# A change to a kernel

A Trainium2 kernel in raw Bass. Each change is traced through the code before it is run; then its result is given, and at the end why.

## The inputs

From the reference program:

~~~python
kernel_name = 'mk_perceiver_d1_seqx_r2_18a80c'
~~~

The reference program's inputs, by name, type and shape:

~~~text
x: float32 [4, 128, 512]
ctx_768: float32 [4, 2048, 384]
L0_xattn_Wq: float32 [512, 512]
L0_xattn_bq: float32 [512]
L0_xattn_Wk: float32 [384, 512]
L0_xattn_bk: float32 [512]
L0_xattn_Wv: float32 [384, 512]
L0_xattn_bv: float32 [512]
L0_attn_W_dq: float32 [512, 128]
L0_attn_W_uq: float32 [128, 512]
L0_attn_q_ln_g: float32 [128]
L0_attn_q_ln_b: float32 [128]
L0_attn_W_dkv: float32 [512, 128]
L0_attn_W_ukv: float32 [128, 1024]
L0_attn_kv_ln_g: float32 [128]
L0_attn_kv_ln_b: float32 [128]
L0_attn_W_o: float32 [512, 512]
L0_ffn_gate_w: float32 [16, 512]
L0_ffn_bias_e: float32 [16]
L0_ffn_up_w: float32 [16, 256, 512]
L0_ffn_down_w: float32 [16, 512, 256]
L0_ffn_shared_up: float32 [1024, 512]
L0_ffn_shared_down: float32 [512, 1024]
~~~

## The kernel

This version passes the check below. Parts that the changes do not touch are left out, as marked.

~~~python
from contextlib import ExitStack
import math
import numpy as np
import concourse.bass as bass
from concourse import mybir
P = 128
F32 = mybir.dt.float32
F32R = mybir.dt.float32r
U8 = mybir.dt.uint8
I32 = mybir.dt.int32
ALU = mybir.AluOpType
ACT = mybir.ActivationFunctionType
AX = mybir.AxisListType
SHARED_BLOCKS = 4
def layer_program(nc, x, ctx_in, ctxT_in, wqT, wkT, wv, wd, wu, woT, experts, bq, bk, bv, gate, bias_e,
                  gammas_betas, out):
    NB, S, D = x.shape
# ... lines 18 to 28 left out
    NX = experts.shape[0]
    NE = gate.shape[2]
    NSH = NX - NE
    IC = 2
    HALF = DC * IC * P
    T = NB * S
    GROUPS, PER, TOP_GROUPS, TOP_K, ROUTED_SCALE = 4, 4, 2, 4, 2.5
# ... lines 36 to 38 left out
    MORE = T // SLOT - 1
    NS = (T * TOP_K + NE * (SLOT - 1)) // SLOT
    NG = -(-NS // NQ)
    GS = NE // NQ
    ND = NQ * (NG - GS)
    NK = TOP_K * NB
    XSCALE = float(D) ** -0.5
    HSCALE = float(DH) ** -0.5
    RING, RING_T = 3, 4
    NW = 5
    W_V, W_D, W_O = range(2, NW)
    TDB = TD + 2
    assert S == P and HALF == IC * D and NE == GROUPS * PER and wd.shape[2] == 2 * P
    assert NB == 4 and HT == 4 and ROWS == 4 and NCH == KT == 4 and NSH == SHARED_BLOCKS
    with ExitStack() as es:
        def sb(name, shape, dt=F32):
            return es.enter_context(nc.sbuf_tensor(name, shape, dt))
        def at(name, shape, offset, dt=F32):
            return nc.alloc_sbuf_tensor_at(name, shape, dt, offset=offset)
        def f32(ap):
            return ap.bitcast(F32)
        def sem(name):
            return es.enter_context(nc.semaphore(name))
        ident = sb("ident", [P, P])
        upper = sb("upper", [P, P])
        lowest = sb("lowest", [P, 1])
        mhalf = sb("mhalf", [P, 2])
        earlier = sb("earlier", [P, NE, NE])
        ones = sb("ones", [P, 1])
# ... lines 68 to 75 stand in the diff
        bias4 = sb("bias4", [P, TC + 1])
        gate_s = sb("gate_s", [P, DC, NE])
        gate_at = -(-nc.sbuf_base // 32) * 32
        gate_h = sb("gate_h", [P, DC, NE], F32R)
        gate_l = sb("gate_l", [P, DC, NE], F32R)
        bias_s = sb("bias_s", [P, NE])
        gb_s = sb("gb_s", [P, 2, 2])
        res = sb("res", [P, NB, D])
        xn_at = -(-nc.sbuf_base // 32) * 32
        xn = sb("xn", [P, 2, D])
        xT_at = -(-nc.sbuf_base // 32) * 32
        xT_h = sb("xT_h", [P, DC, T], F32R)
        xT_l = sb("xT_l", [P, DC, T], F32R)
        raw_at = -(-nc.sbuf_base // 32) * 32
        raw = sb("raw", [P, 2, 2 * HALF])
        qk_s_at = -(-nc.sbuf_base // 32) * 32
        qk_s = sb("qk_s", [P, 2, D])
        v_s = sb("v_s", [P, 2, D])
        hw_at = -(-nc.sbuf_base // 32) * 32
        hw = sb("hw", [P, 2, HEADS // ROWS * P])
        odd_at = -(-nc.sbuf_base // 32) * 32
        sb("odd_space", [P, 2 * HT * P])
        bv_s = at("bv_s", [P, D], odd_at)
        hwT_odd = at("hwT_odd", [P, 2, HT * P], odd_at)
# ... lines 100 to 124 left out
        RING_B, S_B, QK_B, WV_B, CT_B, W_B = ((RING + RING_T) * KT * TD * 4, 2 * NKEY * 4, 2 * TC * T * 4, 2 * TC * D * 4,
                                              4 * TC * CHUNK * 4, 4 * HALF * 4)
        EXPERT_B = 2 * HALF * 4
        ring_at = -(-nc.sbuf_base // 32) * 32
        sb("arena", [P, (RING_B + S_B + QK_B + WV_B + CT_B + 2 * W_B) // 4])
        s_at = ring_at + RING_B
# ... lines 131 to 136 left out
        def wx_place(e):
            return wx_at + e * EXPERT_B
        ring = at("ring", [P, RING, KT, TD], ring_at)
        ring_T = at("ring_T", [P, RING_T, TC, CHUNK], ring_at + RING * KT * TD * 4)
# ... lines 141 to 143 left out
        qk_h = at("qk_h", [P, TC, T], qk_at, F32R)
        qk_l = at("qk_l", [P, TC, T], qk_at + TC * T * 4, F32R)
# ... lines 146 to 156 left out
        onorm = at("onorm", [P, TD], uw_at + 4 * 3 * HALF)
        cqn = at("cqn", [P, 2 * P], uw_at + 4 * (3 * HALF + TD))
        oT_h, oT_l = DW[:, 2 * HALF:2 * HALF + TD], DW[:, 2 * HALF + TD:2 * HALF + 2 * TD]
        aT_first = DW[:, 2 * HALF + 2 * TD:3 * HALF + 2 * TD].rearrange("p (i t) -> p i t", i=2)
        aT_last = at("aT_last", [P, 2, HT * P], qk_at + 8192, F32R)
        wd_h, wd_l = DW[:, 0:HALF], DW[:, HALF:2 * HALF]
        def hwT(u):
            even = hwT_first if u < NB * ROWS // 2 else hwT_last
            return (even, hwT_odd)[u % 2][:, u % ROWS // 2, :]
        def aT(b, i):
            return (aT_first if b < NB // 2 else aT_last)[:, i, :]
        u_w = [[UW[:, (2 * p + i) * HALF:(2 * p + i + 1) * HALF] for i in range(2)] for p in range(2)]
        uw2 = [at(f"uw2_{i}", [P, 2, HALF], wx_place((3, 6)[i]), F32R) for i in range(2)]
        d_w = [at(f"d_w{e}", [P, 2, HALF], wx_place((8, 15, 14)[e]), F32R) for e in range(NSH - 1)]
        act = at("act", [P, 2, IC, T], ring_at)
        gh = at("gh", [P, 2, IC, T], wx_place(9), F32R)
        gl = at("gl", [P, 2, IC, T], wx_place(5), F32R)
        gh2 = at("gh2", [P, 2, IC, T], hw_at, F32R)
        gl2 = at("gl2", [P, 2, IC, T], qk_s_at, F32R)
        def u_part(e, i):
            return u_w[e][i] if e < 2 else uw2[e - 2][:, i, :]
        def d_part(e, i):
            return d_w[e][:, i, :]
# ... lines 180 to 186 stand in the diff
        hsT = at("hsT", [P, 2, IC * P], raw_at + (NXS + 3) * D * 4)
        ys = at("ys", [P, NYS, D], qk_s_at)
# ... lines 189 to 203 stand in the diff
        s_cw = at("s_cw", [P, NG], hnb_at)
        from_row = at("from_row", [P, NG], hnb_at + LINE, I32)
        to_row = at("to_row", [P, NG], hden_at, I32)
        slot_expert = at("slot_expert", [P, ND], gate_at, I32)
        group_row = at("group_row", [P, NG], hrd_at)
        spare_row = at("spare_row", [P, NG], hrd_at + LINE)
        entry_no = at("entry_no", [P, TOP_K, NB], hrd_at + 2 * LINE)
        after = [qk_at + QK_B]
        def small(name, shape, dt=F32):
            o = after[0]
            after[0] += -(-math.prod(shape[1:]) // 8) * 32
            assert after[0] <= wx_place(8)
            return at(name, shape, o, dt)
        r_exp = small("r_exp", [P, NB, NE])
        r_sel = small("r_sel", [P, NB, NE])
        r_pos = small("r_pos", [P, NB, NE])
        r_is = small("r_is", [P, TOP_K, NB * NE])
        r_one, r_sco, r_sc, r_msk, r_rank = (small(f"r_{n}", [P, NB, NE]) for n in ("one", "sco", "sc", "msk", "rank"))
        r_w, r_cw = r_one, r_sc
        r_gs, r_gr, r_gm = (small(f"r_{n}", [P, NB, GROUPS]) for n in ("gs", "gr", "gm"))
        r_sum = small("r_sum", [P, NB])
        r_nt, r_base, r_end, r_from, r_back = (small(f"r_{n}", [P, NE]) for n in ("nt", "base", "end", "from", "back"))
        pos4, row4, group4, cw4 = (small(n, [P, NK]) for n in ("pos4", "row4", "group4", "cw4"))
# ... lines 227 to 237 left out
        r_at = at("r_at", [P, TOP_K, NB * NE], raw_at + 12288)
        r_more = at("r_more", [P, NE, MORE], raw_at + 13312)
        r_ended = at("r_ended", [P, ND, NE], raw_at + 12288)
        x_rows = nc.dram_tensor("x_rows", (T, D), F32, kind="Internal").ap()
        y_rows = nc.dram_tensor("y_rows", (T * TOP_K + NG * P, D), F32, kind="Internal").ap()
        bank = [es.enter_context(nc.psum_tensor(f"bank{i}", [P, 512], F32)) for i in range(8)]
        x_in, small_in = [sem(f"x_in{b}") for b in range(NB)], sem("small_in")
        raw_in = [sem("raw_in0"), sem("raw_in1")]
        ctx_at = [sem(f"ctx_in{i}") for i in range(RING)]
        ctxT_at = [sem(f"ctxT_in{i}") for i in range(RING_T)]
        consts, numbers = sem("consts"), sem("numbers")
        w_hi, w_lo = sem("w_hi"), sem("w_lo")
        wqk_in, bqk_in = [sem(f"wqk_in{h}") for h in range(DC)], sem("bqk_in")
        wq_hi, wk_hi, wq_lo_ok, wk_lo_ok, bk_ok = (sem(n) for n in ("wq_hi", "wk_hi", "wq_lo_ok", "wk_lo_ok", "bk_ok"))
        m_mm, mhi_ok, mlo_ok, row_mm, row_ok, bias_mm, bias_ok = (sem(n) for n in (
            "m_mm", "mhi_ok", "mlo_ok", "row_mm", "row_ok", "bias_mm", "bias_ok"))
        LO_V, LO_D, LO_O = 1, 2, 3
        u_hi, u_lo, d_hi, d_lo = sem("u_hi"), sem("u_lo"), sem("d_hi"), sem("d_lo")
        var_ok, rstd_ok, xn_ok, xT_mm, xhi_ok, xlo_ok = (sem(n) for n in ("var_ok", "rstd_ok", "xn_ok", "xT_mm", "xhi_ok", "xlo_ok"))
        small_ok, wu_in = sem("small_ok"), sem("wu_in")
        bv_ok = sem("bv_ok")
        qk_mm, qkhi_ok, qklo_ok, c_mm, c_ok = (sem(n) for n in ("qk_mm", "qkhi_ok", "qklo_ok", "c_mm", "c_ok"))
        cThi_ok, cTlo_ok, s_mm, s_ok, xnb_ok, w_ok, wT_mm, wT_ok, o_mm, o_ok = (sem(n) for n in (
            "cThi_ok", "cTlo_ok", "s_mm", "s_ok", "xnb_ok", "w_ok", "wT_mm", "wT_ok", "o_mm", "o_ok"))
        oT_mm, oThi_ok, oTlo_ok, att_mm, down_mm, var2_ok, rstd2_ok, cqn_ok, cqT_mm, cf_ok = (sem(n) for n in (
            "oT_mm", "oThi_ok", "oTlo_ok", "att_mm", "down_mm", "var2_ok", "rstd2_ok", "cqn_ok", "cqT_mm", "cf_ok"))
        qkv_mm, qkv_ok, hs_mm, hnb_ok, exp_ok, hrd_ok, hw_ok, hwT_mm, hwT_ok, a_mm, ahi_ok, alo_ok, wo_mm, x2_ok = (sem(n) for n in (
            "qkv_mm", "qkv_ok", "hs_mm", "hnb_ok", "exp_ok", "hrd_ok", "hw_ok", "hwT_mm", "hwT_ok", "a_mm", "ahi_ok", "alo_ok", "wo_mm", "x2_ok"))
        lg_mm, rexp_ok, sel_ok, cnt_mm, cnt_ok, ent_ok, ent_mm, idx_ok = (sem(n) for n in (
            "lg_mm", "rexp_ok", "sel_ok", "cnt_mm", "cnt_ok", "ent_ok", "ent_mm", "idx_ok"))
        up_mm, relu_ok, sq_ok, g_ok, acc_mm, base_ok, y_out = (sem(n) for n in (
            "up_mm", "relu_ok", "sq_ok", "g_ok", "acc_mm", "base_ok", "y_out"))
        y_ok = [sem(f"y_ok{b}") for b in range(NB)]
        rows_out = [sem(f"rows_out{b}") for b in range(NB)]
# ... lines 272 to 284 stand in the diff
        def tok(b):
            return slice(b * S, (b + 1) * S)
        LAG = 5
        POST = NCH - 1 + LAG + 1
        U_STEP = POST + 4
        UNITS = NB * ROWS
        WO_STEP = U_STEP + ROWS - 1 + 3
        STEPS = WO_STEP + NCH * (NB - 1) + 3
        B_S, B_W, B_O, B_POST, B_A = 2, 3, 4, 5, 7
        B_ACC, B_UP = (1, B_O, B_A, B_S), ((B_POST, 0), (6, B_W))
        def rows_bank(b):
            return 1 if b < NB // 2 else B_S
        FIRST = 2
        HT_TOK = T // 2
        UP_SPLIT, DOWN_SPLIT = (25, 26), (28, 30)
        UP_STEP = ((26, 27), (28, 28))
        DOWN_STEP = ((30, 31), (31, 32))
        B_XT, B_H, B_HT, B_Y = (0, B_POST), (6, B_W), (1, B_O), (B_A, B_S)
        def half_bank(e, h):
            return B_UP[e][0] if h else B_POST
        def half(h):
            return slice(h * HT_TOK, (h + 1) * HT_TOK)
        def s_bank(g):
            return (B_S, 1)[g % 2]
# ... lines 309 to 318 left out
        norm_no = {(kind, b): NB + i for i, (_, kind, b) in enumerate(order)}
# ... lines 320 to 328 left out
        def _(sp):
            for h in range(DC):
                sp.dma_start(res[:, h, :], x[h]).then_inc(x_in[h], 16)
# ... lines 332 to 371 left out
            def load_expert(e):
                n = 2 * HALF if e < NSH - 1 else HALF
                sp.dma_start(raw[:, e % 2, 0:n], experts[e, :, 0:n]).then_inc(raw_in[e % 2], 16)
# ... lines 375 to 377 left out
            def load_routed(e):
                o = e * 2 * HALF
                sp.dma_start(WX[:, o:o + 2 * HALF], experts[NSH + e]).then_inc(wx_in[e // NQ], 16)
            sp.wait_ge(o_mm, G)
            for e in (0, 1, 2, 4):
                load_routed(e)
            for e in range(FIRST):
                sp.wait_ge(u_lo, e + 1)
                sp.wait_ge(d_lo, e + 1)
                load_expert(e + FIRST)
            sp.wait_ge(wo_mm, NB)
            load_routed(10)
            load_routed(11)
            sp.wait_ge(up_mm, 2 * FIRST)
            load_routed(12)
            load_routed(13)
            sp.wait_ge(up_mm, IC * FIRST + IC)
            load_routed(3)
            sp.wait_ge(up_mm, IC * NSH)
            load_routed(6)
            sp.wait_ge(idx_ok, 1)
            load_routed(7)
            sp.wait_ge(acc_mm, FIRST)
            for e in (5, 9, 8, 15):
# ... lines 402 to 416 stand in the diff
            sp.wait_ge(y_out, 16 * NB)
        @block.gpsimd
        def _(pool):
            nc.gpsimd.memset(ident[:], 0.0).then_inc(pool_link, 1)
            nc.gpsimd.memset(upper[:], 0.0).then_inc(pool_link, 1)
            nc.gpsimd.memset(earlier[:], 1.0).then_inc(pool_link, 1)
            nc.gpsimd.memset(lowest[:], -3.4e38).then_inc(consts, 1)
            nc.gpsimd.memset(mhalf[:], -0.5).then_inc(consts, 1)
            nc.gpsimd.memset(ones[:], 1.0)
            pool.wait_ge(pool_link, 3)
            nc.gpsimd.affine_select(out=ident[:], in_=ident[:], compare_op=ALU.not_equal, fill=1.0, base=0,
                                    pattern=[[-1, P]], channel_multiplier=1).then_inc(consts, 1)
            nc.gpsimd.affine_select(out=upper[:], in_=upper[:], compare_op=ALU.is_ge, fill=1.0, base=0,
                                    pattern=[[-1, P]], channel_multiplier=1).then_inc(consts, 1)
            nc.gpsimd.affine_select(out=earlier[:], in_=earlier[:], compare_op=ALU.is_gt, fill=0.0, base=0,
                                    pattern=[[1, NE], [-1, NE]], channel_multiplier=0).then_inc(consts, 1)
            pool.wait_ge(consts, 5)
            def numbers_of(dst, pattern, base=0, by_partition=0):
                return nc.gpsimd.iota(dst[:], pattern, base=base, channel_multiplier=by_partition, allow_small_or_imprecise_dtypes=True)
            numbers_of(own_row, [[SLOT, NE]])
            numbers_of(filled, [[SLOT, MORE]], SLOT)
            numbers_of(place_no, [[1, TOP_K]]).then_inc(numbers, 1)
            def inverse_root(n):
# ... lines 440 to 446 left out
            for step in range(1, STEPS):
# ... lines 448 to 458 left out
                if (b := batch_at(step, WO_STEP)) is not None:
# ... lines 460 to 462 left out
                    nc.gpsimd.dma_start(x_rows[tok(b), :], xn[:, n % 2, :]).then_inc(rows_out[b], 16)
            pool.wait_ge(o_mm, G)
            numbers_of(token_no, [[1, T]])
            numbers_of(row_no, [[1, P]])
            numbers_of(group_row, [[P, NG]])
            numbers_of(spare_row, [[P, NG]], T * TOP_K + 1, 1)
            numbers_of(entry_no, [[1, TOP_K], [TOP_K * P, NB]], 1, TOP_K).then_inc(numbers, 1)
            pool.wait_ge(u_hi, NSH)
            nc.gpsimd.tensor_tensor(u_part(NSH - 1, 1), raw[:, 1, 0:HALF], f32(u_part(NSH - 1, 0)), ALU.subtract).then_inc(u_lo_pool, 1)
            def gather_rows(s):
                if s >= NXS:
                    pool.wait_ge(xsT_mm, s - NXS + 1)
                nc.gpsimd.indirect_dma_start(
                    out=xs[:, s % NXS, :], out_offset=None, in_=x_rows,
                    in_offset=bass.IndirectOffsetOnAxis(ap=from_row[:, s:s + 1], axis=0),
                ).then_inc(xs_in[s % NXS], 16)
            def scatter_rows(s):
                pool.wait_ge(ys_ok, s + 1)
                nc.gpsimd.indirect_dma_start(
                    out=y_rows, out_offset=bass.IndirectOffsetOnAxis(ap=to_row[:, s:s + 1], axis=0),
                    in_=ys[:, s % NYS, :], in_offset=None,
                ).then_inc(ys_out[s % NYS], 16)
# ... lines 485 to 488 left out
            for s in range(NXS):
# ... lines 490 to 492 left out
            for s in range(NG - NL, NG):
                nc.gpsimd.indirect_dma_start(
                    out=y_rows, out_offset=bass.IndirectOffsetOnAxis(ap=to_row[:, s:s + 1], axis=0),
                    in_=zeros[:], in_offset=None,
                ).then_inc(zeros_out, 16)
            for s in range(NXS, NG + NXS - 1):
                if s < NG:
                    gather_rows(s)
                if s - NXS - 3 >= 0:
                    scatter_rows(s - NXS - 3)
            for s in range(NG - 4, NG - NL):
                scatter_rows(s)
        @block.scalar
        def _(act_e):
# ... lines 507 to 515 left out
            def rows_hi(n, b, src):
                act_e.wait_ge(xT_mm, n + 1)
                copy(xT_h[:, :, tok(b)], src[:, :].rearrange("p (c t) -> p c t", c=DC)).then_inc(xhi_ok, 1)
# ... lines 519 to 524 left out
            def squares(e):
                for m in range(IC):
                    a = act[:, e % 2, m, :]
                    act_e.wait_ge(up_mm, IC * e + m + 1)
                    act_e.wait_ge(g_ok, FIRST + e % 2 + 1)
                    nc.scalar.activation(a, bank[B_UP[e % 2][m]][:], ACT.Relu).then_inc(relu_ok, 1)
                    act_e.wait_ge(relu_ok, IC * e + m + 1)
                    if e == NSH - 1:
                        nc.scalar.activation(act3[:, m, :], a, ACT.Square).then_inc(sq_ok, 1)
                    else:
                        nc.scalar.activation(inner(gh, gh2, e, m), a, ACT.Square)
                        nc.scalar.activation(a, a, ACT.Square).then_inc(sq_ok, 1)
            def squares_half(e, h):
                k = FIRST * h + e + 1
# ... lines 539 to 543 left out
                nc.scalar.activation(a, a, ACT.Square).then_inc(sq_ok, 1)
# ... lines 545 to 570 left out
            for step in range(1, STEPS):
                if (b := batch_at(step, WO_STEP)) is not None:
                    act_e.wait_ge(a_mm, b + 1)
                    copy(aT(b, 0), bank[B_A][:]).then_inc(ahi_ok, 1)
                    if b == NB - 1:
                        for e in range(FIRST, NSH):
                            up_hi(e)
                            if e < NSH - 1:
# ... lines 579 to 617 left out
                for e in range(FIRST):
# ... lines 619 to 652 left out
            for e in range(FIRST):
                squares_half(e, 1)
            for e in range(FIRST, NSH):
                squares(e)
            def group_hidden(g):
                act_e.wait_ge(hs_up, g + 1)
# ... lines 659 to 666 left out
            def group_results(g):
                act_e.wait_ge(ys_mm, g + 1)
                if g >= NYS:
                    act_e.wait_ge(ys_out[g % NYS], 16 * (g // NYS))
                y = ys if g < NG - NL else ys_h
                nc.scalar.activation(y[:, g % NYS, :], bank[B_Y[g % 2]][:], ACT.Identity,
# ... lines 673 to 676 left out
            def copy_up(g, expert):
                q = NQ - 1
                if g == GS:
                    act_e.wait_ge(up_mm, IC * NSH)
                    for i in range(GS):
                        act_e.wait_ge(wx_in[i], 16 * NQ)
                if (v := last_user(g, q)) is not None:
                    act_e.wait_ge(hs_up, v + 1)
                copy(up_copy[place(g, q)][:], WX[:, bass.ds(expert * (2 * HALF), HALF)]).then_inc(up_third, 1)
            def copy_down(g, expert):
                q = NQ - 1
                if g == GS:
                    act_e.wait_ge(acc_mm, NSH - 1)
                if (v := last_user(g, q)) is not None:
                    act_e.wait_ge(ys_mm, v + 1)
                copy(down_copy[place(g, q)][:], WX[:, bass.ds(expert * (2 * HALF) + HALF, HALF)]).then_inc(down_third, 1)
# ... lines 693 to 707 left out
        def _(dve):
            V_ = nc.vector
            links = [0]
            def link(ins):
                links[0] += 1
                ins.then_inc(dve_link, 1)
                dve.wait_ge(dve_link, links[0])
# ... lines 715 to 723 left out
            def moments(n, b):
                link(V_.bn_stats(stats[:, n, :], res[:, b, :]))
                link(V_.bn_aggr(mv[:, n, :], stats[:, n, :]))
                V_.tensor_scalar(var[:, n:n + 1], mv[:, n, 1:2], EPS, None, ALU.add).then_inc(var_ok, 1)
            def normalise(n, b):
# ... lines 729 to 734 left out
                V_.tensor_scalar(xn[:, n % 2, :], res[:, b, :], mv[:, n, 0:1], rstd[:, n:n + 1],
                                 ALU.subtract, ALU.mult).then_inc(xn_ok, 1)
            def rows_lo(n, b, src):
                dve.wait_ge(xhi_ok, n + 1)
                V_.tensor_tensor(xT_l[:, :, tok(b)], src[:, :].rearrange("p (c t) -> p c t", c=DC),
                                 f32(xT_h[:, :, tok(b)]), ALU.subtract).then_inc(xlo_ok, 1)
# ... lines 741 to 754 left out
            def gated(e):
                for m in range(IC):
                    dve.wait_ge(sq_ok, IC * e + m + 1)
                    V_.tensor_tensor(inner(gl, gl2, e, m), act[:, e % 2, m, :], f32(inner(gh, gh2, e, m)), ALU.subtract).then_inc(g_ok, 1)
            def gated_half(e, h):
                dve.wait_ge(sq_ok, FIRST * h + e + 1)
# ... lines 761 to 763 left out
            def ranks(dst, c, v, n):
# ... lines 765 to 775 left out
                link(V_.tensor_reduce(out=dst[:], in_=all_pairs, op=ALU.add, axis=AX.X))
            def routing():
# ... lines 778 to 781 left out
                link(V_.tensor_scalar(flat(r_one), flat(r_exp), 1.0, None, ALU.add))
                link(V_.reciprocal(flat(r_sco), flat(r_one)))
                link(V_.tensor_tensor(r_sc[:], r_sco[:], bias_s[:].unsqueeze(1).to_broadcast([P, NB, NE]), ALU.add))
                v = r_sc[:].rearrange("p b (g e) -> p (b g) e", g=GROUPS)
                V_.tensor_tensor(r_pair[:, :, 0:3], v[:, :, 0:3], v[:, :, 1:4], ALU.add)
                V_.tensor_tensor(r_pair[:, :, 3:5], v[:, :, 0:2], v[:, :, 2:4], ALU.add)
                link(V_.tensor_tensor(r_pair[:, :, 5:6], v[:, :, 0:1], v[:, :, 3:4], ALU.add))
# ... lines 789 to 794 left out
                V_.tensor_scalar(flat(r_sel), flat(r_rank), float(TOP_K), None, ALU.is_lt).then_inc(sel_ok, 1)
                dve.wait_ge(sel_ok, 1)
            def weights():
                dve.wait_ge(u_lo_pool, 1)
                link(V_.tensor_tensor(flat(r_w), flat(r_sel), flat(r_sco), ALU.mult))
                link(V_.tensor_reduce(out=r_sum[:], in_=r_w[:], op=ALU.add, axis=AX.X))
                link(V_.tensor_scalar(r_sum[:], r_sum[:], 1e-20, None, ALU.add))
# ... lines 802 to 804 left out
                link(V_.tensor_tensor(r_is[:], flat(r_rank).unsqueeze(1).to_broadcast([P, TOP_K, NB * NE]),
                                      place_no[:].unsqueeze(2).to_broadcast([P, TOP_K, NB * NE]), ALU.is_equal))
                by_place(cw4, r_cw)
            def by_place(dst, values):
                link(V_.tensor_tensor(r_at[:], r_is[:], flat(values).unsqueeze(1).to_broadcast([P, TOP_K, NB * NE]), ALU.mult))
                link(V_.tensor_reduce(out=dst[:], in_=r_at[:].rearrange("p k (b e) -> p (k b) e", b=NB), op=ALU.add, axis=AX.X))
            def rows_of_groups():
# ... lines 812 to 816 left out
                link(V_.tensor_reduce(out=r_nt[:], in_=r_more[:], op=ALU.add, axis=AX.X))
                link(V_.tensor_tensor(r_before[:], r_nt[:].unsqueeze(1).to_broadcast([P, NE, NE]), earlier[:], ALU.mult))
                link(V_.tensor_reduce(out=r_base[:], in_=r_before[:], op=ALU.add, axis=AX.X))
                link(V_.tensor_scalar(r_from[:], r_base[:], float(NE - 1), float(SLOT), ALU.add, ALU.mult))
                V_.tensor_tensor(r_back[:], own_row[:], r_from[:], ALU.subtract)
                number = bank[B_A][:, 0:NB * NE].rearrange("p (b e) -> p b e", b=NB)
                link(V_.tensor_tensor(r_pos[:], r_from[:].unsqueeze(1).to_broadcast([P, NB, NE]), number, ALU.add))
# ... lines 824 to 826 left out
                V_.tensor_tensor(r_pos[:], r_pos[:], own, ALU.add).then_inc(cnt_ok, 1)
# ... lines 828 to 840 left out
            def slot_experts():
                link(V_.tensor_tensor(r_end[:], r_base[:], r_nt[:], ALU.add))
                link(V_.tensor_tensor(r_ended[:], row_no[:, 0:ND].unsqueeze(2).to_broadcast([P, ND, NE]),
                                      r_end[:].unsqueeze(1).to_broadcast([P, ND, NE]), ALU.is_ge))
                link(V_.tensor_reduce(out=s_exp[:], in_=r_ended[:], op=ALU.add, axis=AX.X))
                link(V_.tensor_scalar(slot_expert[:], s_exp[:], float(NE - 1), None, ALU.min))
            def group_entries():
# ... lines 848 to 852 left out
                V_.tensor_scalar(s_token[:], s_ent[:, NG - NL:NG], 0.0, -float(T), ALU.is_equal, ALU.mult)
                V_.tensor_scalar(from_row[:], s_int[:], 2, None, ALU.logical_shift_right)
                V_.scalar_tensor_tensor(out=to_row[:], in0=s_ent[:], scalar=1.0, in1=s_free[:],
                                        op0=ALU.subtract, op1=ALU.add).then_inc(idx_ok, 1)
                dve.wait_ge(idx_ok, 1)
                link(V_.tensor_copy(s_row[:], from_row[:, NG - NL:NG]))
                link(V_.tensor_tensor(s_token[:], s_token[:], s_row[:], ALU.add))
# ... lines 860 to 898 left out
            for t in range(TC):
                dve.wait_ge(qkhi_ok, t + 1)
                V_.scalar_tensor_tensor(out=qk_l[:, t, :], in0=bank[4 + t][:], scalar=bias4[:, t:t + 1],
                                        in1=f32(qk_h[:, t, :]), op0=ALU.add, op1=ALU.subtract).then_inc(qklo_ok, 1)
            def small_parts():
# ... lines 904 to 906 left out
                V_.tensor_tensor(res[:], res[:], bv_s[:].unsqueeze(1).to_broadcast([P, NB, D]), ALU.add).then_inc(bv_ok, 1)
            def query_constants():
                dve.wait_ge(c_mm, 1)
                link(V_.tensor_reduce(out=ccol[:], in_=bank[3][:, 0:2 * NB].rearrange("p (b i) -> p b i", b=NB), op=ALU.add, axis=AX.X))
                V_.tensor_scalar(ccol[:], ccol[:], bias4[:, TC:TC + 1], None, ALU.add).then_inc(c_ok, 1)
                dve.wait_ge(c_ok, 1)
            for step in range(1, STEPS):
                if (b := batch_at(step, WO_STEP)) is not None:
                    dve.wait_ge(ahi_ok, b + 1)
                    V_.tensor_tensor(aT(b, 1), bank[B_A][:], f32(aT(b, 0)), ALU.subtract).then_inc(alo_ok, 1)
                    if b == NB - 1:
                        up_lo(FIRST)
                        down_lo(FIRST)
# ... lines 920 to 924 left out
                if (b := batch_at(step, POST + 1)) is not None:
                    dve.wait_ge(att_mm, b + 1)
                    dve.wait_ge(bv_ok, 1)
                    link(V_.tensor_tensor(res[:, b, :], bank[B_POST][:], res[:, b, :], ALU.add))
# ... lines 929 to 953 left out
                if 0 <= g < G:
# ... lines 955 to 958 left out
                    V_.tensor_scalar(sc[:, b % 2, c * CHUNK:(c + 1) * CHUNK], bank[s_bank(g)][:], ccol[:, b:b + 1], None,
                                     ALU.add, ALU.max, accum_out=xmax[:, g:g + 1]).then_inc(s_ok, 1)
# ... lines 961 to 970 left out
                if (b := batch_at(step, POST + 2)) is not None:
# ... lines 972 to 978 left out
                    V_.tensor_scalar(var2[:, b, :], mv2[:, b, :, 1], EPS, None, ALU.add).then_inc(var2_ok, 1)
# ... lines 980 to 994 left out
                if (b := batch_at(step, WO_STEP)) is not None:
                    dve.wait_ge(wo_mm, b + 1)
                    V_.tensor_tensor(res[:, b, :], bank[B_S][:], res[:, b, :], ALU.add).then_inc(x2_ok, 1)
# ... lines 998 to 1003 left out
                for e in range(FIRST):
# ... lines 1005 to 1015 left out
            gated(FIRST)
            slot_experts()
            group_entries()
            def group_rows(g):
                dve.wait_ge(xsT_mm, g + 1)
                if g >= 2:
                    dve.wait_ge(hs_up, g - 1)
                V_.tensor_copy(xsT[:, g % 2, :], bank[B_XT[g % 2]][:]).then_inc(xsT_ok, 1)
            def middle_of(g):
                d = NQ * (g - GS) + 1
                _, values = nc.values_load_multi_w_load_instructions(
                    slot_expert[0:1, d:d + NQ - 2], engines=[mybir.EngineType.DVE], min_val=0, max_val=NE - 1)
                return values
            def copy_up(g, q, expert):
                if g == GS and q == 1:
                    dve.wait_ge(up_mm, IC * NSH)
                    for i in range(GS):
                        dve.wait_ge(wx_in[i], 16 * NQ)
                if (v := last_user(g, q)) is not None:
                    dve.wait_ge(hs_up, v + 1)
                V_.tensor_copy(up_copy[place(g, q)][:], WX[:, bass.ds(expert * (2 * HALF), HALF)]).then_inc(up_copied, 1)
            def copy_down(g, q, expert):
                if g == GS and q == 1:
                    dve.wait_ge(acc_mm, NSH - 1)
                if (v := last_user(g, q)) is not None:
                    dve.wait_ge(ys_mm, v + 1)
                V_.tensor_copy(down_copy[place(g, q)][:], WX[:, bass.ds(expert * (2 * HALF) + HALF, HALF)]).then_inc(down_copied, 1)
            group_rows(0)
            group_rows(1)
            dve.wait_ge(acc_mm, NSH - 1)
            for b in range(NB):
                V_.tensor_tensor(res[:, b, :], bank[B_ACC[b]][:], res[:, b, :], ALU.add).then_inc(base_ok, 1)
            def tokens_of(g):
                i = g - (NG - NL)
                dve.wait_ge(xsT_mm, NG - NXS + i + 1)
                V_.tensor_scalar(of_token[:, i, :], token_no[:], s_token[:, i:i + 1], None, ALU.is_equal).then_inc(token_ok, 1)
# ... lines 1052 to 1057 stand in the diff
            for g in range(NG + 2):
                if GS <= g - 2:
# ... lines 1060 to 1088 stand in the diff
            def split_mm(dst, a, b, start, stop):
                mm(dst, a[0], b[1], start=start, stop=False)
                mm(dst, a[0], b[0], start=False, stop=False)
                return mm(dst, a[1], b[0], start=False, stop=stop)
            def rows_T(n, dst):
                pe.wait_ge(xn_ok, n + 1)
                for c in range(DC):
                    last = nc.tensor.transpose(dst[:, c * P:(c + 1) * P], xn[:, n % 2, c * P:(c + 1) * P], ident[:])
                last.then_inc(xT_mm, 1)
            pe.wait_ge(consts, 5)
            def queries_to_keys(h):
                pe.wait_ge(wq_lo_ok, h + 1)
                pe.wait_ge(wk_lo_ok, h + 1)
                if h == 0:
                    pe.wait_ge(bk_ok, 1)
                for d in range(DC):
                    o = h * D + d * P
                    last = split_mm(bank[d][:, 0:TDB], (wq_h[:, o:o + P], wq_l[:, o:o + P]), (wk2[:, 0, h, :], wk2[:, 1, h, :]),
                                    h == 0, h == DC - 1)
                    if h == DC - 1:
                        last.then_inc(m_mm, 1)
            for h in range(DC - 1):
                queries_to_keys(h)
                rows_T(h, bank[4 + h])
# ... lines 1113 to 1115 left out
            for h in range(DC):
                for i in range(2):
                    last = mm(bank[7][0:2, 0:TDB], bq2[:, h, :], wk2[:, i, h, :], start=h == 0 and i == 0, stop=h == DC - 1 and i == 1)
            last.then_inc(row_mm, 1)
            for c in range(DC):
# ... lines 1121 to 1126 left out
                if c == 0:
                    pe.wait_ge(row_ok, 1)
                    pe.wait_ge(mlo_ok, DC)
                    for t in range(TC):
                        mm(bank[3][:, 2 * NB + t:2 * NB + t + 1], row_s[:, t * P:(t + 1) * P], ones[0:2, 0:1], start=True, stop=True)
                    mm(bank[3][:, 2 * NB + TC:2 * NB + TC + 1], row_s[:, TD:TD + 1].to_broadcast([2, P]), ones[0:2, 0:1],
                       start=True, stop=True).then_inc(bias_mm, 1)
            def query_constants():
                for b in range(NB):
                    for c in range(DC):
                        mm(bank[3][:, 2 * b:2 * b + 2], xT_h[:, c, tok(b)], M2[:, :, c, TD], start=c == 0, stop=False)
                        last = mm(bank[3][:, 2 * b:2 * b + 2], xT_l[:, c, tok(b)], M2[:, :, c, TD], start=False, stop=c == DC - 1)
                last.then_inc(c_mm, 1)
            def up(e, between=None):
                pe.wait_ge(u_lo, min(e + 1, NSH - 1))
                if e == NSH - 1:
# ... lines 1143 to 1151 left out
            def down_tile(e, b, first=False, final=False):
                for m in range(IC):
                    o = m * D
                    last = split_mm(bank[B_ACC[b]][:], (inner(gh, gh2, e, m)[:, tok(b)], inner(gl, gl2, e, m)[:, tok(b)]),
# ... lines 1156 to 1174 left out
            def first_experts(step):
                for e in range(FIRST):
# ... lines 1177 to 1191 left out
            def pair_scores(u):
# ... lines 1193 to 1196 left out
                for j in range(HT):
                    for i in range(2):
                        rows = slice((r + i) * DH, (r + i + 1) * DH)
                        o = slice(j * P, (j + 1) * P)
                        last = mm(bank[hs_bank(u + i)][:, o], qk_s[rows, 0, o], qk_s[rows, 1, o], start=True, stop=True)
# ... lines 1202 to 1211 left out
            for step in range(1, STEPS):
# ... lines 1213 to 1234 left out
                if 0 <= g < G:
# ... lines 1236 to 1243 left out
                    for t in range(TC):
                        last = split_mm(bank[s_bank(g)][:], (qk_h[:, t, tok(b)], qk_l[:, t, tok(b)]),
# ... lines 1246 to 1251 left out
                if (b := batch_at(step, POST + 2)) is not None:
                    pe.wait_ge(w_lo, LO_D)
                    pe.wait_ge(xlo_ok, norm_no["middle", b] + 1)
                    for c in range(DC):
                        o = c * 2 * P
                        last = split_mm(bank[B_POST][:, 0:2 * P], (xT_h[:, c, tok(b)], xT_l[:, c, tok(b)]),
                                        (wd_h[:, o:o + 2 * P], wd_l[:, o:o + 2 * P]), c == 0, c == DC - 1)
                    last.then_inc(down_mm, 1)
                if (b := batch_at(step, POST + 3)) is not None:
                    pe.wait_ge(cf_ok, b + 1)
                    pe.wait_ge(wu_in, 16)
                    for i in (1, 0):
# ... lines 1264 to 1267 left out
                        for j in range(HT):
                            last = mm(bank[(B_S, B_POST)[i]][:, j * P:(j + 1) * P], wu_s[:, i * D + j * P:i * D + (j + 1) * P],
# ... lines 1270 to 1291 left out
                if 0 <= g < G:
# ... lines 1293 to 1297 left out
                    for k in range(KT):
                        last = mm(bank[B_O][:, 0:TD], wT[:, g % 2, k * P:(k + 1) * P], ring[:, g % RING, k, :],
# ... lines 1300 to 1303 left out
                if (u := unit_at(step, 2)) is not None and u % ROWS == ROWS - 1:
# ... lines 1305 to 1309 left out
                    for j in range(HT):
                        for r in range(ROWS):
                            h = j * ROWS + r
                            last = mm(bank[B_A][r * DH:(r + 1) * DH, j * P:(j + 1) * P], v_s[:, b % 2, h * DH:(h + 1) * DH],
# ... lines 1314 to 1329 left out
                if (b := batch_at(step, POST + 3)) is not None:
                    pe.wait_ge(qkv_ok, 3 * b + 2)
                    mm(bank[B_S][:], cf[:, 1, :], wu_s[:, 2 * D:3 * D], start=True, stop=True).then_inc(qkv_mm, 1)
                if (b := batch_at(step, WO_STEP + 2)) is not None:
                    pe.wait_ge(xlo_ok, norm_no["last", b] + 1)
                    for c in range(DC):
                        last = split_mm(bank[rows_bank(b)][:, 0:NE], (xT_h[:, c, tok(b)], xT_l[:, c, tok(b)]),
# ... lines 1337 to 1340 left out
            for e in range(FIRST):
                pe.wait_ge(relu_ok, FIRST)
# ... lines 1343 to 1345 left out
            def down_half(e):
                pe.wait_ge(g_ok, FIRST + e + 1)
# ... lines 1348 to 1350 left out
            def counts():
# ... lines 1352 to 1354 left out
                mm(bank[B_A][:, 0:NB * NE], upper[:], sel, start=True, stop=False)
                for j in range(1, NB):
                    mm(bank[B_A][:, j * NE:NB * NE], ones[:, 0:1].to_broadcast([P, P]), sel[:, 0:(NB - j) * NE], start=False, stop=j == NB - 1)
                for b in range(NB):
                    last = mm(bank[B_A][:, NB * NE:(NB + 1) * NE], ones[:, 0:1].to_broadcast([P, P]), sel[:, b * NE:(b + 1) * NE], start=b == 0, stop=b == NB - 1)
                last.then_inc(cnt_mm, 1)
            def entries():
                pe.wait_ge(ent_ok, 1)
                pe.wait_ge(relu_ok, IC * FIRST + 1)
                for q in range(NK):
                    last = mm(bank[B_POST][:, 0:2 * NG], in_row[:, q, :], in_group[:, q, :], start=q == 0, stop=q == NK - 1)
                last.then_inc(ent_mm, 1)
            pe.wait_ge(relu_ok, FIRST + 1)
            up(2, counts)
            pe.wait_ge(relu_ok, FIRST + 2)
# ... lines 1370 to 1374 left out
            def group_rows_T(g):
                pe.wait_ge(xs_in[g % NXS], 16 * (g // NXS + 1))
                if g == 0:
                    pe.wait_ge(relu_ok, IC * FIRST + 2)
                elif g == 1:
                    pe.wait_ge(idx_ok, 1)
                else:
                    pe.wait_ge(xsT_ok, g - 1)
                for c in range(DC):
                    last = nc.tensor.transpose(bank[B_XT[g % 2]][:, c * P:(c + 1) * P], xs[:, g % NXS, c * P:(c + 1) * P], ident[:])
# ... lines 1385 to 1389 left out
            def group_up(g):
                pe.wait_ge(xsT_ok, g + 1)
# ... lines 1392 to 1396 left out
                if g < 2:
                    pe.wait_ge(relu_ok, IC * NSH)
                else:
                    pe.wait_ge(hs_ok, g - 1)
                for c in range(DC):
                    for q in range(NQ):
                        o = c * IC * P
                        if g < GS:
                            w = WX[:, (NQ * g + q) * 2 * HALF + o:(NQ * g + q) * 2 * HALF + o + IC * P]
                        elif q == 0:
                            w = WX[:, bass.ds(first[g] * (2 * HALF) + o, IC * P)]
                        else:
                            w = up_copy[place(g, q)][:, o:o + IC * P]
                        last = mm(bank[B_H[g % 2]][q * SLOT:(q + 1) * SLOT, 0:IC * P],
                                  xsT[:, g % 2, c * P + q * SLOT:c * P + (q + 1) * SLOT], w, start=c == 0, stop=c == DC - 1)
                last.then_inc(hs_up, 1)
# ... lines 1413 to 1416 left out
                else:
                    pe.wait_ge(hsT_ok, g - 1)
                for m in range(IC):
                    last = nc.tensor.transpose(bank[B_HT[g % 2]][:, m * P:(m + 1) * P], hs[:, g % 2, m * P:(m + 1) * P], ident[:])
                last.then_inc(hsT_mm, 1)
            def group_down(g):
                pe.wait_ge(hsT_ok, g + 1)
                if g >= 2:
                    pe.wait_ge(ys_ok, g - 1)
                if g - 2 >= NG - NL:
                    pe.wait_ge(ylo_ok, g - 2 - (NG - NL) + 1)
                if g >= GS:
                    pe.wait_ge(down_copied, (NQ - 2) * (g - GS + 1))
                    pe.wait_ge(down_third, g - GS + 1)
                for m in range(IC):
                    for q in range(NQ):
                        o = HALF + m * D
                        if g < GS:
                            w = WX[:, (NQ * g + q) * 2 * HALF + o:(NQ * g + q) * 2 * HALF + o + D]
                        elif q == 0:
                            w = WX[:, bass.ds(first[g] * (2 * HALF) + o, D)]
                        else:
                            w = down_copy[place(g, q)][:, m * D:(m + 1) * D]
# ... lines 1440 to 1445 stand in the diff
                if g < NG:
                    group_up(g)
                if GS <= g + 1 < NG:
                    first_of(g + 1)
                if 1 <= g <= NG:
# ... lines 1451 to 1466 stand in the diff
                    last = mm(bank[B_END[b]][:], of_token[:, i, tok(b)], ys_l[i][:], start=False, stop=i == NL - 1)
                last.then_inc(end_mm, 1)
def kernel(**inputs):
    import concourse.bacc as bacc
    from concourse.bass_utils import run_bass_kernel_spmd
    a = {k: np.asarray(v) for k, v in inputs.items()}
    D = a["x"].shape[2]
    def rows(w):
        return w.reshape(-1, P, w.shape[1]).transpose(1, 0, 2)
    up_w, down_w = a["L0_ffn_up_w"], a["L0_ffn_down_w"]
    inner = up_w.shape[1]
    shared_up = a["L0_ffn_shared_up"].reshape(SHARED_BLOCKS, inner, D)
    shared_down = a["L0_ffn_shared_down"].reshape(D, SHARED_BLOCKS, inner).transpose(1, 0, 2)
    ups = np.concatenate([shared_up, up_w]).transpose(0, 2, 1)
    downs = np.concatenate([shared_down, down_w]).transpose(0, 2, 1)
    n = len(ups)
    ups = ups.reshape(n, D // P, P, inner).transpose(0, 2, 1, 3).reshape(n, P, -1)
    downs = downs.reshape(n, inner // P, P, D).transpose(0, 2, 1, 3).reshape(n, P, -1)
    c = a["ctx_768"]
    ctxT = c.reshape(-1, P, 4, c.shape[2] // P, P).transpose(0, 4, 3, 2, 1).reshape(-1, P, 4 * c.shape[2])
    gb = np.stack([a["L0_attn_q_ln_g"], a["L0_attn_q_ln_b"], a["L0_attn_kv_ln_g"], a["L0_attn_kv_ln_b"]], axis=1)
    arrays = {
        "x": a["x"],
        "ctx": a["ctx_768"],
        "ctxT": ctxT,
        "wqT": rows(a["L0_xattn_Wq"].T),
        "wkT": rows(a["L0_xattn_Wk"].T),
# ... lines 1494 to 1496 left out
        "woT": rows(a["L0_attn_W_o"].T),
        "experts": np.concatenate([ups, downs], axis=2),
        "bq": a["L0_xattn_bq"].reshape(-1, P).T,
        "bk": a["L0_xattn_bk"].reshape(-1, P).T,
        "bv": a["L0_xattn_bv"],
        "gate": rows(a["L0_ffn_gate_w"].T),
# ... lines 1503 to 1512 left out
~~~

## The check

Each version is built for the chip and then run in the instruction-level simulator with its race detector on. The run must end, and the outputs must be finite and agree with the reference within bounds. A version can fail by a data race, a semaphore race, a deadlock, NaN or inf, wrong values, a read of memory that it has not written, or a refusal by the build. The simulator fills memory that was never written with NaN and refuses most reads of bytes that still belong to an earlier tile.

## Change 1, to the kernel above

~~~diff
--- before.py
+++ after.py
@@ -68,8 +68,8 @@
         filled = sb("filled", [P, MORE])
         own_row = sb("own_row", [P, NE])
         place_no = sb("place_no", [P, TOP_K])
-        s_token = sb("s_token", [P, 3])
-        s_row = sb("s_row", [P, 3])
+        s_token = sb("s_token", [P, 4])
+        s_row = sb("s_row", [P, 4])
         bq_s = sb("bq_s", [P, DC])
         bk_s = sb("bk_s", [P, DC])
         bq2 = sb("bq2", [P, DC, 2], F32R)
@@ -180,7 +180,7 @@
         def inner(first, second, e, m):
             return (first if e < 2 else second)[:, e % 2, m, :]
         WX = at("WX", [P, NE * 2 * HALF], wx_at)
-        NXS, NYS = 4, 3
+        NXS, NYS = 4, 4
         xs = at("xs", [P, NXS, D], raw_at)
         xsT = at("xsT", [P, 2, D], raw_at + NXS * D * 4)
         hs = at("hs", [P, 2, IC * P], raw_at + (NXS + 2) * D * 4)
@@ -189,15 +189,16 @@
         NC = 4
         up_copy = [at(f"up_copy{i}", [P, HALF], xT_at + i * HALF * 4) for i in range(NC)]
         down_copy = [at(f"down_copy{i}", [P, HALF], (ring_at, hw_at)[i // 2] + i % 2 * HALF * 4) for i in range(NC)]
-        d3_w = at("d3_w", [P, IC, D], wx_place(0))
-        yr = [[at(f"yr{b}_{i}", [P, 2, D], wx_place(1 + 2 * b + i)) for i in range(2)] for b in range(NB)]
+        by_expert = WX[:].rearrange("p (e x) -> p e x", e=NE)
+        yr = [by_expert[:, 1 + k // 2:1 + 2 * NB:2, k % 2 * D:(k % 2 + 1) * D] for k in range(TOP_K)]
+        d3_w = at("d3_w", [P, IC, D], xn_at)
         act3 = at("act3", [P, IC, T], wt_at)
         NL = NYS
         zeros = at("zeros", [P, D], xn_at)
         token_no = at("token_no", [P, T], ring_at + 2 * HALF * 4)
         of_token = at("of_token", [P, NL, T], raw_at, F32R)
         ys_h = at("ys_h", [P, NYS, D], qk_s_at, F32R)
-        ys_l = [at(f"ys_l{i}", [P, D], (qk_s_at + NYS * D * 4, xn_at, xn_at + D * 4)[i], F32R) for i in range(NL)]
+        ys_l = [at(f"ys_l{i}", [P, D], wx_place(8 + i) if i else ring_at + 2 * HALF * 4, F32R) for i in range(NL)]
         B_END = (0, 5, 6, 3)
         LINE = -(-NG // 8) * 32
         row_no = at("row_no", [P, P], masked_at)
@@ -272,13 +273,12 @@
         xs_in = [sem(f"xs_in{i}") for i in range(NXS)]
         wx_in = [sem(f"wx_in{g}") for g in range(GS)]
         ys_out = [sem(f"ys_out{i}") for i in range(NYS)]
-        yr_in = [sem(f"yr_in{b}") for b in range(NB)]
+        yr_in = [sem(f"yr_in{k}") for k in range(TOP_K)]
         xsT_mm, xsT_ok, hs_up, hs_ok, hsT_mm, hsT_ok, ys_mm, ys_ok = (sem(n) for n in (
             "xsT_mm", "xsT_ok", "hs_up", "hs_ok", "hsT_mm", "hsT_ok", "ys_mm", "ys_ok"))
         up_copied, down_copied, up_third, down_third = sem("up_copied"), sem("down_copied"), sem("up_third"), sem("down_third")
         u_lo_pool, d3_in = sem("u_lo_pool"), sem("d3_in")
         zeros_out, token_ok, ylo_ok, end_mm = (sem(n) for n in ("zeros_out", "token_ok", "ylo_ok", "end_mm"))
-        yr_second = [sem(f"yr_second{b}") for b in range(NB)]
         dve_link, pool_link = sem("dve_link"), sem("pool_link")
         IN_SLOT = (2, 1)
         NSMALL = 5
@@ -402,15 +402,14 @@
                 load_routed(e)
             sp.wait_ge(acc_mm, FIRST + 1)
             load_routed(14)
+            sp.wait_ge(zeros_out, 16 * NL)
+            sp.dma_start(d3_w[:].rearrange("p m d -> p (m d)"), experts[NSH - 1, :, HALF:2 * HALF]).then_inc(d3_in, 16)
             sp.wait_ge(hs_up, NG)
-            sp.dma_start(d3_w[:].rearrange("p m d -> p (m d)"), experts[NSH - 1, :, HALF:2 * HALF]).then_inc(d3_in, 16)
-            sp.wait_ge(zeros_out, 16 * NL)
             for i in range(NYS):
                 sp.wait_ge(ys_out[i], 16 * len(range(i, NG - NL, NYS)))
-            for b in range(NB):
-                y = y_rows[b * P * TOP_K:(b + 1) * P * TOP_K, :].rearrange("(p k) d -> p k d", k=TOP_K)
-                for i in range(2):
-                    sp.dma_start(yr[b][i][:], y[:, 2 * i:2 * i + 2, :]).then_inc((yr_in, yr_second)[i][b], 16)
+            y = y_rows[0:T * TOP_K, :].rearrange("(b p k) d -> p b k d", b=NB, k=TOP_K)
+            for k in range(TOP_K):
+                sp.dma_start(yr[k], y[:, :, k, :]).then_inc(yr_in[k], 16)
             for b in range(NB):
                 sp.wait_ge(y_ok[b], 1)
                 sp.dma_start(out[b], res[:, b, :]).then_inc(y_out, 16)
@@ -1052,6 +1051,10 @@
             def results_lo(g):
                 i = g - (NG - NL)
                 dve.wait_ge(ys_ok, g + 1)
+                if i == 0:
+                    dve.wait_ge(token_ok, NL)
+                if i == 1:
+                    dve.wait_ge(hs_up, NG)
                 V_.scalar_tensor_tensor(out=ys_l[i][:], in0=bank[B_Y[g % 2]][:], scalar=s_cw[:, g:g + 1],
                                         in1=f32(ys_h[:, g % NYS, :]), op0=ALU.mult, op1=ALU.subtract).then_inc(ylo_ok, 1)
             middle = {}
@@ -1060,29 +1063,32 @@
                     copy_down(g - 2, 2, middle.pop(g - 2)[1])
                 if GS <= g - 1 < NG:
                     copy_down(g - 1, 1, middle[g - 1][0])
+                if g in (NG - 1, NG):
+                    results_lo(g - 3)
                 if GS <= g + 1 < NG:
                     middle[g + 1] = middle_of(g + 1)
                     copy_up(g + 1, 1, middle[g + 1][0])
                     copy_up(g + 1, 2, middle[g + 1][1])
-                if NG - NL < g <= NG:
-                    tokens_of(g - 1)
+                if NG - NL <= g + 1 < NG:
+                    tokens_of(g + 1)
                 if g + 2 < NG:
                     group_rows(g + 2)
-            for g in range(NG - NL, NG):
-                results_lo(g)
-            def add_rows(b):
-                for i in range(2):
-                    dve.wait_ge((yr_in, yr_second)[i][b], 16)
-                    for k in range(2):
-                        link(V_.tensor_tensor(res[:, b, :], res[:, b, :], yr[b][i][:, k, :], ALU.add))
+            def add_rows(k, h):
+                b = slice(2 * h, 2 * h + 2)
+                dve.wait_ge(yr_in[k], 16)
+                return V_.tensor_tensor(res[:, b, :], res[:, b, :], yr[k][:, b, :], ALU.add)
             def add_last(b):
                 dve.wait_ge(end_mm, b + 1)
                 V_.tensor_tensor(res[:, b, :], res[:, b, :], bank[B_END[b]][:], ALU.add).then_inc(y_ok[b], 1)
+            results_lo(NG - 2)
+            add_rows(0, 0)
+            link(add_rows(0, 1))
+            results_lo(NG - 1)
+            for k in range(1, TOP_K):
+                add_rows(k, 0)
+                link(add_rows(k, 1))
             for b in range(NB):
-                add_rows(b)
-                if b >= 1:
-                    add_last(b - 1)
-            add_last(NB - 1)
+                add_last(b)
         @block.tensor
         def _(pe):
             mm = nc.tensor.matmul
@@ -1440,6 +1446,13 @@
                         last = mm(bank[B_Y[g % 2]][q * SLOT:(q + 1) * SLOT, :],
                                   hsT[:, g % 2, m * P + q * SLOT:m * P + (q + 1) * SLOT], w, start=m == 0, stop=m == IC - 1)
                 last.then_inc(ys_mm, 1)
+            def last_shared(b):
+                if b == 0:
+                    pe.wait_ge(xsT_ok, NG)
+                    pe.wait_ge(d3_in, 16)
+                    pe.wait_ge(sq_ok, FIRST * 2 + IC * (NSH - FIRST))
+                for m in range(IC):
+                    mm(bank[B_END[b]][:], act3[:, m, tok(b)], d3_w[:, m, :], start=m == 0, stop=False)
             down(2, lambda: group_rows_T(0), final=True)
             group_rows_T(1)
             for g in range(NG + 2):
@@ -1451,16 +1464,15 @@
                     group_hidden_T(g - 1)
                 if g + 2 < NG:
                     group_rows_T(g + 2)
+                if g >= NG:
+                    last_shared(g - NG)
                 if g >= 2:
                     group_down(g - 2)
-            pe.wait_ge(xsT_ok, NG)
             pe.wait_ge(hs_ok, NG)
-            pe.wait_ge(d3_in, 16)
-            pe.wait_ge(sq_ok, FIRST * 2 + IC * (NSH - FIRST))
+            for b in range(2, NB):
+                last_shared(b)
             pe.wait_ge(token_ok, NL)
             for b in range(NB):
-                for m in range(IC):
-                    mm(bank[B_END[b]][:], act3[:, m, tok(b)], d3_w[:, m, :], start=m == 0, stop=False)
                 for i in range(NL):
                     pe.wait_ge(ylo_ok, i + 1)
                     mm(bank[B_END[b]][:], of_token[:, i, tok(b)], ys_h[:, (NG - NL + i) % NYS, :], start=False, stop=False)
~~~

### Trace

**Step 1. The hunks in order.**
- `s_token`, `s_row`: width 3 to 4.
- `NYS` 3 to 4, so `NL = NYS` is 4; `ys`, `ys_h`, `of_token`, `ys_out` grow.
- `yr` becomes four strided views of `WX`; `d3_w` moves from `wx_place(0)` to `xn_at`; `ys_l[0]` moves onto `token_no`, `ys_l[1..3]` to `wx_place(9..11)`.
- `yr_in` is per k; `yr_second` goes.
- SP: the `d3_w` load moves before `hs_up`; four `yr` loads replace eight.
- DVE: `results_lo` gains two waits and moves partly into the loop; `tokens_of` runs two trips earlier; `add_rows(k, h)` is new.
- PE: `last_shared(b)` moves partly into the group loop, on banks 0, 5, 6, 3.

**Step 2. Sizes.** D = 512, T = 512, HALF = 1024, NE = 16, TOP_K = 4. `middle_of` loads NQ - 2 values for q = 1, 2 and ACT takes q = NQ - 1, which fits NQ = 4, SLOT = 32, GS = 4. NS = (2048 + 496) // 32 = 79 and NG = 20. The last NL groups are 16 to 19. The widened small tiles go from 12 to 16 bytes, and `[:, NG - NL:NG]` is 4 columns, matching them.

**Step 3. Does `ys` still fit?** Four slots take 8192 bytes from `qk_s_at`; `qk_s` and `v_s` take 4096 each, so `ys` ends where `hw` begins. `gl2` also lies there, but only index 0 (e = 2) is written through `gated(FIRST)`, and `down(2, ...)` precedes every `group_down` in PE order, whose `ys_mm` gates ACT. Slot 3 holds nothing that the printed lines still read.

**Step 4. Scatter counts.** The pool loop runs s = 4..22 and calls `scatter_rows(s - 7)`, that is 0..15. The closing `range(NG - 4, NG - NL)` is range(16, 16), empty. Exactly groups 0..15 are scattered and 16..19 receive `zeros`. `ys_out[i]` reaches 16 * 4 = 64 on each slot. SP waits for `16 * len(range(i, 16, 4))` = 64, and ACT for g = 16..19 waits 16 * (g // 4) = 64. The counts agree, and rows 0..2047 of `y_rows` are all written before the `yr` loads.

**Step 5. `d3_w` on `xn_at`.** It takes 4096 bytes, the size of `xn`, and covers `zeros`. Could the load overwrite `zeros` while a scatter reads it? `sp.wait_ge(zeros_out, 16 * NL)` is 64, four complete DMAs, so their reads are over. The zero scatters use `to_row`, which follows routing, which follows the last transposes of `xn`. The `rows_out` waits and the `zeros` memset are in lines left out. `ys_l` has left `xn_at`, so no printed later write touches `d3_w`.

**Step 6. The `yr` views.** k = 0, 1 take experts 1, 3, 5, 7 (1:9:2), columns 0..511 and 512..1023; k = 2, 3 take 2, 4, 6, 8. No two overlap, and `ys_l[1..3]` lie in experts 9, 10, 11. Only the up halves are used. Can `group_down` or `copy_down` still read those bytes? They start at `+ HALF`, column 1024. The up half is read by `group_up` and both `copy_up`s, all finished at `hs_up` = 20, on which SP waits. Source `y[:, :, k, :]` is [128, 4, 512], as is the destination, with partitions in dim 0 on the SBUF side, as the Trainium skill's DMA page requires.

**Step 7. `of_token`.** `tokens_of(16 + i)` writes bytes of `xs` slot i after `xsT_mm` >= 17 + i. The last gather into slot i is group 16 + i, already transposed by then. Four rows end at `raw_at` + 8192, where `xsT` starts.

**Step 8. Does DVE hang on its own `token_ok`?** `tokens_of(g + 1)` runs for 16 <= g + 1 < 20, at g = 15..18. `results_lo(16)` runs at g = 19, so all four increments were issued earlier and `token_ok` reaches 4. That wait also protects `token_no` before `ys_l[0]` overwrites it. `down_copy` 0 and 1 end at `ring_at` + 8192, just below.

**Step 9. Cross-engine waits.**
- DVE g = 15 needs `xsT_mm` 17: PE does it at g = 14, needing `xsT_ok` 15 from DVE g = 12.
- DVE g = 18 needs `xsT_mm` 20: PE g = 17, needing `xsT_ok` 18 (DVE g = 15) and copies for group 17 (DVE g = 16).
- DVE g = 19, `results_lo(16)` needs `ys_ok` 17: PE `group_down(16)` at g = 18, whose last copy is `copy_down(16, 2)` at DVE g = 18.
- DVE g = 20, `results_lo(17)` needs `group_down(17)` (copy at DVE g = 19) and `hs_up` 20, from PE g = 19 with `copy_up(19)` at DVE g = 18.
- PE g = 20, `group_down(18)` needs `ylo_ok` 1 and `copy_down(18, 2)`, which precedes `results_lo(17)` at DVE g = 20. PE g = 21 needs `ylo_ok` 2 and `copy_down(19, 2)` at DVE g = 21.

Each dependence points backward, so no cycle forms. `add_rows(0, ...)` before `results_lo(19)` waits on `yr_in[0]`, which needs `hs_up` 20, the zero scatters and scatters 0..15.

**Step 10. `last_shared`.** At g = 20, b = 0 writes bank 0 and at g = 21, b = 1 writes bank 5; both are `B_XT`, and `xsT_ok` = 20 means DVE has read them for the last time. Banks 6 and 3 are `B_H`; b = 2, 3 still follow `hs_ok` = 20. `d3_in` comes from a load that depends on nothing late, and `sq_ok` = 4 + 4 = 8 is the former count. The `first_mm` of each bank precedes its `start=False` matmuls, with no other start in between, so the sums survive.

**Step 11. `add_rows` order.** `add_rows(0, 0)` has no increment; `link(add_rows(0, 1))` waits on the next one. Is the first half safe to reread? The Trainium skill's PSUM page calls VectorE's queue strict FIFO, and `link` holds DVE until the later instruction completes. The `r_pair` sequence relies on the same completion order. k = 1..3 follow link by link, and `add_last` follows the final link. Both halves cover all four batches for every k.

**Step 12. Weighing.** No fault follows from the printed lines. The riskiest accesses are `ys_l[1..3]` written into `WX` during the last groups, closed by `dve.wait_ge(hs_up, NG)`, and `ys_l[0]` over `token_no`, closed by `dve.wait_ge(token_ok, NL)`. What remains is the stepped view's acceptance and the left-out waits. The forecast is a pass.

Verdict before the run: it passes the check (chance of passing: 85 in 100).

### Result

The version passed the check. It also gave the right result on a Trainium2 chip.

## Why change 1 passed

A near version failed with a data race:

~~~text
RaceCondition: Single-core race (core 0)
WRITE(ys_l0_101) without proper synchronization with prior op READ(token_no_98) which is DVE instruction #441, but this WRITE is only synchronized with DVE instructions through #437.
Prior Instruction I-3182 : DVE TensorScalarPtr wait:S[xsT_mm]>=20 out=[dt.float32r@of_token_99_set+1536:[[2048, 128], [1, 512]]] in=[dt.float32@token_no_98_set:[[512, 128], [1, 512]], dt.float32@s_token_set+3:[[4, 128], [1, 1]]] op0=AluOpType.is_equal reverse0=False op1=AluOpType.bypass reverse1=False apply_transpose=False is_tensor_scalar_addr=False is_scalar_tensor_tensor=False is_tensor_tensor_scan=False negate_second_output=False  update:S[token_ok]++1
[cut]
~~~

From that version to this one:

~~~diff
--- before.py
+++ after.py
@@ -1052,4 +1052,6 @@
                 i = g - (NG - NL)
                 dve.wait_ge(ys_ok, g + 1)
+                if i == 0:
+                    dve.wait_ge(token_ok, NL)
                 if i == 1:
                     dve.wait_ge(hs_up, NG)
~~~

The change puts `ys_l[0]` at `ring_at + 2 * HALF * 4`, the address of `token_no`. `tokens_of` reads `token_no` on DVE, and `results_lo` for i = 0 writes `ys_l[0]` on the same engine. That is where it could most easily break: program order on DVE does not by itself count as ordering a write after an earlier instruction's read.

Without the line, the near version's message says so. WRITE `ys_l0_101` clashes with READ `token_no_98`, DVE instruction #441, while the write is synchronized with DVE only through #437. The printed prior instruction waits `xsT_mm` >= 20, reads `s_token` column 3 and writes `of_token` at +1536. It is the fourth `tokens_of`, issued at g = 18; only two `copy_down` copies stand between it and `results_lo(16)` at g = 19.

The line `dve.wait_ge(token_ok, NL)` under `if i == 0:` waits for 4. Each `tokens_of` raises `token_ok` by one when it completes, so 4 means all four reads of `token_no` are over. The wait cannot hang, since all four were issued earlier on the same queue. The rule comes from the message; the Trainium skill's PSUM page says that the ScalarE and VectorE queues are strict FIFO, which alone did not satisfy the checker. What the chip does without the wait: not run.

The trace in hindsight. The forecast was right. Step 8 decided it: it puts `results_lo(16)` after all four `tokens_of` and says the wait "protects `token_no` before `ys_l[0]` overwrites it", the very pair of the near version's message. Step 12 names that line again.

Step 11 holds: it joins strict FIFO to a wait on the completion of the later instruction, which covers the earlier, unlinked `add_rows(0, 0)`. The message counts in the same way, "synchronized with DVE instructions through #437". FIFO with no such wait did not order `tokens_of` and `results_lo` for the checker. The pass bears step 11 out for the simulator.

Step 5 rested on left-out `rows_out` waits and the `zeros` memset; step 12 left the stepped view's acceptance open. The pass settles both for the checker.

To carry over. When a change places a new buffer on bytes that an earlier instruction of the same VectorE queue reads, look, before the first write, for a wait from which that reader's completion follows (here its own semaphore `token_ok`, at the full count) or an explicit drain; queue order alone did not satisfy the race detector here.
